# A change to a kernel

A Trainium2 kernel in raw Bass. Each change is traced through the code before it is run; then its result is given, and at the end why.

## The inputs

From the reference program:

~~~python
kernel_name = 'mk_adj_preln_d1_adj_r2_a7cd4d'
_drawn_inputs = setup_inputs
def setup_inputs(seed: int=0):
    np.random.seed(seed)
    _w = jnp.asarray
    def _rec_inputs():
        import jax
        import jax.numpy as jnp
        _gk = jax.random.key(seed)
        x = -9.806e-05 + 1 * jax.random.normal(jax.random.fold_in(_gk, 1), (8192, 128), jnp.float32)
        _a = jax.random.bernoulli(jax.random.fold_in(_gk, 2), 0.000488281, (8192, 8192))
        _a = jnp.logical_or(_a, jnp.eye(8192, dtype=bool))
        _af = _a.astype(jnp.float32)
        adj = _af
        return (x, adj)
    x, adj = _rec_inputs()
    def _L0_gnn_setup():
        import jax, jax.numpy as jnp
        import numpy as np
        N, F_IN, HEADS, F_OUT = (2048, 128, 4, 32)
        DENSITY = 0.05
        key = jax.random.key(seed)
        k_x, k_adj, k_w, k_as, k_ad, k_b = jax.random.split(key, 6)
        x = jax.random.normal(k_x, (N, F_IN), dtype=jnp.float32)
        adj = (jax.random.uniform(k_adj, (N, N)) < DENSITY).astype(jnp.float32)
        adj = jnp.maximum(adj, jnp.eye(N, dtype=jnp.float32))
        weight = jax.random.normal(k_w, (HEADS * F_OUT, F_IN), dtype=jnp.float32) * 0.1
        att_src = jax.random.normal(k_as, (1, HEADS, F_OUT), dtype=jnp.float32) * 0.1
        att_dst = jax.random.normal(k_ad, (1, HEADS, F_OUT), dtype=jnp.float32) * 0.1
        bias = jax.random.normal(k_b, (HEADS * F_OUT,), dtype=jnp.float32) * 0.1
        return {'x': x, 'adj_matrix': adj, 'weight': weight, 'att_src': att_src, 'att_dst': att_dst, 'bias': bias}
    _L0_gnn_all = _L0_gnn_setup()
    _L0_gnn_in = {k: v for k, v in _L0_gnn_all.items() if k in ('weight', 'att_src', 'att_dst', 'bias')}
    del _L0_gnn_all
    return {'x': x, 'adj': adj, 'L0_gnn_weight': _L0_gnn_in['weight'], 'L0_gnn_att_src': _L0_gnn_in['att_src'], 'L0_gnn_att_dst': _L0_gnn_in['att_dst'], 'L0_gnn_bias': _L0_gnn_in['bias']}
def setup_inputs(seed=0):
    import zlib
    import numpy as np
    out = dict(_drawn_inputs(seed))
    spreads = {}
    factors = {}
    for name, (base, spread) in spreads.items():
        noise = np.random.default_rng([zlib.crc32(name.encode()), seed]).standard_normal(out[name].shape)
        drawn = base * np.exp(spread * noise) if base else spread * noise
        out[name] = jnp.asarray(drawn.astype(out[name].dtype))
    for name, factor in factors.items():
        out[name] = (out[name] * factor).astype(out[name].dtype)
    return out
~~~

## The kernel

This version passes the check below. Parts that the changes do not touch are left out, as marked.

~~~python
from contextlib import ExitStack
import concourse.bass as bass
from concourse import mybir
F32 = mybir.dt.float32
BF16 = mybir.dt.bfloat16
U16 = mybir.dt.uint16
U32 = mybir.dt.uint32
I32 = mybir.dt.int32
ALU = mybir.AluOpType
ACT = mybir.ActivationFunctionType
AX_X = mybir.AxisListType.X
P = 128
HEADS = 4
EPS = 1e-5
SLOPE = 0.2
PACK = 16
GPT = P // PACK
TOP = 8
SLOTS = 2 * TOP
BITS = 3
BLOCKS = 6
EDGES = BLOCKS * P
PAIR = 2
LEAST = 2.0 ** -126
BIAS_EXP = 127
MANTISSA = 23
class Steps:
    def __init__(self, sem, total, q):
        self.sem, self.total, self.base, self.n = sem, total, q * total, 0
    def mark(self, instruction):
        instruction.then_inc(self.sem, 1)
        self.n += 1
        return self.n
    def wait(self, engine, n=None):
        engine.wait_ge(self.sem, self.base + (self.n if n is None else n))
def const_layout(n_codes):
    widths = [("before", P), ("slot", SLOTS), ("edge_of", BLOCKS), ("pack", GPT)]
    at, cols = 0, {}
    for name, w in widths:
        cols[name] = (at, at + w)
        at += w
    return cols, at
def gat_kernel(nc, x, adj, weight, att_src, att_dst, bias, eye, consts, edges, masks, out, force_dense=False):
    N, F = x.shape
    T = N // P
    PAIRS = T // PAIR
    FO = F // HEADS
    HC = FO + 1
    VAL = HEADS * HC
    ROW = VAL + HEADS
    EXT = F + 2 * HEADS
    CODES = N // PACK
    PG = 4
    GROUPS = T // PG
    RING = 8
    CHUNKS = RING // PAIR
    CT = T // CHUNKS
    NB = PAIR * BLOCKS
    C_OFF = SLOTS
    C_DST = C_OFF + 1
    C_HOT = C_DST + HEADS
    LW = C_HOT + P
    DC = 8
    DCHUNKS = T // DC
    assert CODES == 512 and LW * 3 <= 512
    cols, n_const = const_layout(CODES)
    table = nc.dram_tensor("node_table", (N, ROW), F32, kind="Internal").ap()
    with ExitStack() as ctx:
        def sb(name, shape, dt=F32):
            return ctx.enter_context(nc.sbuf_tensor(name, shape, dt))
        def psum(name, shape, dt=F32):
            return ctx.enter_context(nc.psum_tensor(name, shape, dt))
        def sem(name):
            return ctx.enter_context(nc.semaphore(name))
        ring = sb("ring", [P, RING, CT, PAIR * P])
        x_all = sb("x_all", [P, T, F])
        const_sb = sb("const_sb", [P, n_const])
        edge_no_sb = sb("edge_no_sb", [P, EDGES], U16)
        edge_no = edge_no_sb[:, :]
        mask_sb = sb("mask_sb", [P, 2], U32)
        pack_w = sb("pack_w", [P, GPT], BF16)
        att_col = sb("att_col", [P, 2])
        alpha_dst = sb("alpha_dst", [P, T, HEADS])
# ... lines 84 to 96 left out
        lists = sb("lists", [P, 2, PAIR, LW])
# ... lines 98 to 104 left out
        edge_rows = sb("edge_rows", [P, 2, NB, LW])
# ... lines 106 to 111 left out
        gathered = sb("gathered", [P, 2, NB, ROW])
        logit = sb("logit", [P, NB, HEADS])
        tau = sb("tau", [P, NB, HEADS])
        rden = sb("rden", [P, PAIR, HEADS])
        z_out = sb("z_out", [P, PAIR, F])
        over = sb("over", [P, 5])
        over_any = sb("over_any", [P, 1])
        flag = sb("flag", [P, 1], I32)
        stats = edge_rows[:, 0, 0:3, :].rearrange("p a b -> p (a b)")[:, 0:T * 6].rearrange("p (t s) -> p t s", s=6)
        moments = edge_rows[:, 0, 3, 0:2 * T].rearrange("p (t s) -> p t s", s=2)
        rstd = edge_rows[:, 0, 4, 0:T]
        var_eps = edge_rows[:, 0, 5, 0:T]
        rstd_sq = edge_rows[:, 0, 6, 0:T]
        x_norm = of_target[:, :, 0:PG * P].rearrange("p u (a f) -> p u a f", f=F)
        spare = edge_rows[:, 1].rearrange("p a b -> p (a b)")
        h_T = spare[:, 0:2 * PG * P].rearrange("p (u n) -> p u n", u=2)
        w_sb = spare[:, 1024:1024 + F]
        w_ext = spare[:, 1152:1152 + EXT]
        att_block = spare[:, 1288:1288 + 2 * HEADS]
        bias_sb = spare[:, 1296:1296 + F]
        ident = lists[:, 0, 0, C_HOT:LW]
        ones = of_target[:, 0, 0:P]
        table_rows = gathered[:, :, 0:PG, :]
        ring_flat = ring[:, :, :, :].rearrange("p a b c -> p (a b c)")
        at = [0]
        def carve(*shape):
            n = 1
            for s in shape:
                n *= s
            ap = ring_flat[:, at[0]:at[0] + n]
            at[0] += n
            names = "abcd"[:len(shape)]
            if len(shape) == 1:
                return ap
            return ap.rearrange(f"p ({' '.join(names)}) -> p {' '.join(names)}", **dict(zip(names, shape)))
# ... lines 147 to 155 left out
        ps_codes = psum("ps_codes", [P, 2, PAIR, CODES])
        ps_edge = psum("ps_edge", [P, 2, 512])
        ps_sum = psum("ps_sum", [P, 512])
        ps_misc = psum("ps_misc", [P, 512])
        def edge_view(ap):
            return ap[:, :, 0:3 * LW].rearrange("p k (b c) -> p k b c", c=LW)
        names = """waits_held consts_in att_zeroed att_ready pack_ready ones_ready projection_ready projection_kept
            moments_ready root_ready root_done rstd_ready normed turned relued projected rows_kept rows_in0 rows_in1
            gather_zeroed over_zeroed
            ring_free packed codes_free decode degree_ready offset_done lists_done
            first_found of_target_ready edges_spread edges_kept
            place_steps idx_ready idx_used gathered0 gathered1 logit_added logit_ready tau_ready tau_masked weighted summed
            rden_ready z_scaled z_ready z_stored
            over_ready over_summed flag_ready
            d_adj0 d_adj1 d_src0 d_src1 d_diag_ready d_dst_done d_dst_kept d_logit d_exp d_tau_ready d_product d_added
            d_rden_ready d_z_scaled d_z_ready d_z_stored d_z_free""".split()
        S = {n: sem(n) for n in names}
        ring_in = [sem(f"ring_in{k}") for k in range(RING)]
        ring_used = [sem(f"ring_used{k}") for k in range(RING)]
        N_CONST_DMAS = 13
        block = ctx.enter_context(nc.Block())
        before = const_sb[:, cols["before"][0]:cols["before"][1]]
        slot_no = const_sb[:, cols["slot"][0]:cols["slot"][1]]
        edge_of = const_sb[:, cols["edge_of"][0]:cols["edge_of"][1]]
        pack_f = const_sb[:, cols["pack"][0]:cols["pack"][1]]
        def lagged(i, u, lag):
            n = u - lag
            return i + n // 2, n % 2
        def waited(engine):
            engine.sem_inc(S["waits_held"], 1)
        def slots(engine, slot, first, last, even_from, even_to):
            for s in range(first, even_from):
                slot(s // 2, s % 2, s)
            with engine.Fori(even_from // 2, even_to // 2) as i:
                for u in range(2):
                    slot(i, u, None)
            for s in range(even_to, last):
                slot(s // 2, s % 2, s)
        @block.sync
        def _(sp):
            for u in range(2):
                for b in range(PAIR):
                    sp.dma_start(lists[:, u, b, C_HOT:LW], eye).then_inc(S["consts_in"], 16)
            sp.dma_start(const_sb[:, :], consts).then_inc(S["consts_in"], 16)
            sp.dma_start(edge_no, edges).then_inc(S["consts_in"], 16)
            sp.dma_start(mask_sb[:, :], masks).then_inc(S["consts_in"], 16)
            sp.dma_start(w_sb, weight).then_inc(S["consts_in"], 16)
            sp.dma_start(att_col[:, 0:1], att_src.rearrange("a h f -> (h f) a")).then_inc(S["consts_in"], 16)
            sp.dma_start(att_col[:, 1:2], att_dst.rearrange("a h f -> (h f) a")).then_inc(S["consts_in"], 16)
            sp.dma_start(bias_sb, bias.rearrange("(a f) -> a f", a=1).to_broadcast([P, F])
                         ).then_inc(S["consts_in"], 16)
            for half in range(2):
                rows = slice(half * T // 2, (half + 1) * T // 2)
                sp.dma_start(x_all[:, rows, :], x.rearrange("(t p) f -> p t f", p=P)[:, rows, :]
                             ).then_inc(S["consts_in"], 16)
            with sp.Fori(0, PAIRS // 2) as i:
                for k in range(RING):
                    u, c = k // CHUNKS, k % CHUNKS
                    sp.wait_ge(ring_used[k], i + 1)
                    sp.dma_start(ring[:, k], adj[c * CT * P:(c + 1) * CT * P, bass.ds((2 * i + u) * PAIR * P, PAIR * P)]
                                 .rearrange("(t p) m -> p t m", p=P)).then_inc(ring_in[k], 16)
            sp.wait_ge(S["z_stored"], 16 * PAIRS)
            sp.wait_ge(S["flag_ready"], 1)
            with sp.If(sp.value_load(flag[0:1, 0:1], min_val=0, max_val=P * 5) > 0):
                with sp.Fori(0, T) as m:
                    for c in range(DCHUNKS):
                        sp.wait_ge(S["d_product"], m * DCHUNKS + (c if c > 1 else 1))
                        sp.dma_start(d_adj[:, c % 2], adj[c * DC * P:(c + 1) * DC * P, bass.ds(m * P, P)]
                                     .rearrange("(t p) m -> p t m", p=P)).then_inc(S[f"d_adj{c % 2}"], 16)
                        sp.dma_start(d_src[:, c % 2], table[c * DC * P:(c + 1) * DC * P, :]
                                     .rearrange("(t p) c -> p t c", p=P)).then_inc(S[f"d_src{c % 2}"], 16)
                    sp.wait_ge(S["d_z_ready"], m + 1)
                    sp.dma_start(out[bass.ds(m * P, P), :], d_z).then_inc(S["d_z_stored"], 16)
                    sp.wait_ge(S["d_z_stored"], m * 16 + 16)
                    sp.sem_inc(S["d_z_free"], 1)
        @block.gpsimd
        def _(pool):
            for k in range(RING):
                pool.sem_inc(ring_used[k], 1)
            pool.wait_ge(S["normed"], GROUPS)
            nc.gpsimd.tensor_tensor(x_all[:, :, :], x_all[:, :, :],
                                    bias_sb.unsqueeze(1).to_broadcast([P, T, F]), ALU.add
                                    ).then_inc(S["gather_zeroed"], 1)
            pool.wait_ge(S["rows_in0"], 16 * GROUPS // 2)
            pool.wait_ge(S["rows_in1"], 16 * GROUPS // 2)
            nc.gpsimd.memset(gathered[:, :, :, :], 0.0).then_inc(S["gather_zeroed"], 1)
            pool.wait_ge(S["gather_zeroed"], 2)
            with pool.Fori(0, PAIRS // 2) as i:
                for u in range(2):
                    q = 2 * i + u
                    pool.wait_ge(S["idx_ready"], q + 1)
                    pool.wait_ge(S["summed"], q + 1)
                    waited(pool)
                    for b in range(NB):
                        pool.indirect_dma_start(gathered[:, u, b, :], None, table[:, :],
                                                bass.IndirectOffsetOnAxis(src_idx[:, u, b:b + 1], 0),
                                                bounds_check=N - 1, oob_is_err=False
                                                ).then_inc(S[f"gathered{u}"], 16)
        @block.tensor
        def _(pe):
            pe.sem_inc(S["summed"], 2)
            pe.sem_inc(S["d_product"], 1)
            pe.wait_ge(S["consts_in"], 16 * N_CONST_DMAS)
            pe.wait_ge(S["att_ready"], 1)
            pe.transpose(ps_misc[:, 0:F], w_sb, ident)
            pe.matmul(ps_misc[:, F:EXT], w_sb, att_block, start=True, stop=True
                      ).then_inc(S["projection_ready"], 1)
            turned_at = [ps_sum, ps_misc]
            def turn(g, u):
                pe.wait_ge(S["normed"], g + 1)
                pe.wait_ge(S["relued"], g + 1)
                for a in range(PG):
                    last = pe.transpose(turned_at[u][:, a * P:(a + 1) * P], x_norm[:, u, a, :], ident)
                last.then_inc(S["turned"], 1)
            def project(g, u):
                pe.wait_ge(S["relued"], g + 3)
                pe.wait_ge(S["rows_kept"], g + 1)
                for a in range(PG):
                    last = pe.matmul(ps_edge[:, a // 2, (a % 2) * EXT:(a % 2 + 1) * EXT], h_T[:, u, a * P:(a + 1) * P],
                                     w_ext, start=True, stop=True)
                last.then_inc(S["projected"], 1)
            pe.wait_ge(S["projection_kept"], 1)
            turn(0, 0)
            with pe.Fori(0, GROUPS // 2 - 1) as i:
                turn(2 * i + 1, 1)
                project(2 * i, 0)
                turn(2 * i + 2, 0)
                project(2 * i + 1, 1)
            turn(GROUPS - 1, 1)
            project(GROUPS - 2, 0)
            project(GROUPS - 1, 1)
            pe.wait_ge(S["rows_kept"], GROUPS + 1)
            def pack(i, u, c):
                q = 2 * i + u
                if c == 0:
                    pe.wait_ge(S["codes_free"], q + 1)
                k = u * CHUNKS + c
                pe.wait_ge(ring_in[k], 16 * i + 16)
                halves = ring[:, k].rearrange("p t m -> p (t m)").bitcast(BF16).rearrange(
                    "p (t b m e) -> p t b m e", b=PAIR, m=P, e=2)
                for b in range(PAIR):
                    for t in range(CT):
                        at_code = (c * CT + t) * GPT
                        last = pe.matmul(ps_codes[:, u, b, at_code:at_code + GPT], halves[:, t, b, :, 1],
                                         pack_w[:, :], start=True, stop=True)
                last.then_inc(ring_used[k], 1)
            def offsets(i, u):
                q = 2 * i + u
                pe.wait_ge(S["degree_ready"], q + 1)
                pe.wait_ge(S["lists_done"], q + 1)
                pe.matmul(ps_misc[:, 0:PAIR], before, degree[:, :], start=True, stop=True
                          ).then_inc(S["offset_done"], 1)
            def spread(i, u):
                q = 2 * i + u
                for b in range(PAIR):
                    pe.wait_ge(S["of_target_ready"], 2 * q + (b + 1))
                    pe.wait_ge(S["edges_kept"], 2 * q + (b + 1))
                    for e in range(BLOCKS):
                        last = pe.matmul(ps_edge[:, e // 3, (e % 3) * LW:(e % 3 + 1) * LW],
                                         of_target[:, b, e * P:(e + 1) * P], lists[:, u, b, :], start=True, stop=True)
                    last.then_inc(S["edges_spread"], 1)
            def sum_edges(i, u):
                q = 2 * i + u
                pe.wait_ge(S["weighted"], q + 1)
                pe.wait_ge(S["z_scaled"], q + 1)
                for b in range(PAIR):
                    for e in range(BLOCKS):
                        n = b * BLOCKS + e
                        last = pe.matmul(ps_sum[:, b * VAL:(b + 1) * VAL], edge_rows[:, u, n, C_HOT:LW],
                                         gathered[:, u, n, 0:VAL], start=(e == 0), stop=(e == BLOCKS - 1))
                last.then_inc(S["summed"], 1)
            for c in range(CHUNKS):
                pack(0, 0, c)
            def slot(i, u, s):
                nxt, three = lagged(i, u, -1), lagged(i, u, 2)
                more, body, back = (s is None or s + 1 < PAIRS), (s is None or s < PAIRS), (s is None or s >= 2)
                for c in range(CHUNKS):
                    if more:
                        pack(*nxt, c)
                    if c == 1 and body:
                        offsets(i, u)
                    if c == 2 and back:
                        sum_edges(*three)
                if body:
                    spread(i, u)
            slots(pe, slot, 0, PAIRS + 2, 2, PAIRS - 2)
            pe.wait_ge(S["over_ready"], 1)
            pe.wait_ge(S["ones_ready"], 1)
            pe.matmul(ps_misc[:, 0:5], ones, over[:, :], start=True, stop=True).then_inc(S["over_summed"], 1)
            pe.wait_ge(S["flag_ready"], 1)
            with pe.If(pe.value_load(flag[0:1, 0:1], min_val=0, max_val=P * 5) > 0):
                with pe.Fori(0, T) as m:
# ... lines 348 to 350 left out
                    for c in range(DCHUNKS):
# ... lines 352 to 354 left out
                        for h in range(HEADS):
                            for t in range(DC):
                                last = pe.matmul(ps_sum[:, h * HC:(h + 1) * HC], d_tau[:, t, h, :],
                                                 d_src[:, c % 2, t, h * HC:(h + 1) * HC],
                                                 start=(t == 0), stop=(t == DC - 1))
                        last.then_inc(S["d_product"], 1)
        @block.scalar
        def _(act):
            act.sem_inc(S["relued"], 2)
            act.sem_inc(S["edges_kept"], 1)
            act.wait_ge(S["projection_ready"], 1)
            nc.scalar.copy(w_ext, ps_misc[:, 0:EXT]).then_inc(S["projection_kept"], 1)
            act.wait_ge(S["root_ready"], 1)
            nc.scalar.activation(rstd, var_eps, ACT.Sqrt).then_inc(S["root_done"], 1)
            turned_at = [ps_sum, ps_misc]
            with act.Fori(0, GROUPS // 2) as i:
                for u in range(2):
                    g = 2 * i + u
                    act.wait_ge(S["turned"], g + 1)
                    act.wait_ge(S["projected"], g + 1)
                    nc.scalar.activation(h_T[:, u, :], turned_at[u][:, :], ACT.Relu).then_inc(S["relued"], 1)
                    act.wait_ge(S["rows_kept"], g + 2)
                    act.dma_start(table[bass.ds(g * PG * P, PG * P), :].rearrange("(a p) c -> p a c", p=P),
                                  table_rows[:, u]).then_inc(S[f"rows_in{u}"], 16)
            act.wait_ge(S["gather_zeroed"], 2)
            def keep_edges(i, u):
                q = 2 * i + u
                act.wait_ge(S["summed"], q + 1)
                for b in range(PAIR):
                    act.wait_ge(S["edges_spread"], 2 * q + (b + 1))
                    nc.scalar.copy(edge_rows[:, u, b * BLOCKS:(b + 1) * BLOCKS, :].rearrange("p (k b) c -> p k b c", k=2),
                                   edge_view(ps_edge)).then_inc(S["edges_kept"], 1)
            def exponentials(i, u):
                q = 2 * i + u
                act.wait_ge(S["logit_ready"], q + 1)
                nc.scalar.activation(tau[:, :, :], logit[:, :, :], ACT.Exp).then_inc(S["tau_ready"], 1)
            def store(i, u):
                q = 2 * i + u
                act.wait_ge(S["z_ready"], q + 1)
                act.dma_start(out[bass.ds(q * PAIR * P, PAIR * P), :].rearrange("(b p) f -> p b f", p=P)
                              if not isinstance(q, int) else
                              out[q * PAIR * P:(q + 1) * PAIR * P, :].rearrange("(b p) f -> p b f", p=P),
                              z_out[:, :, :]).then_inc(S["z_stored"], 16)
            def slot(i, u, s):
                if s is None or 2 <= s < PAIRS + 2:
                    exponentials(*lagged(i, u, 2))
                if s is None or s < PAIRS:
                    keep_edges(i, u)
                if s is None or s >= 3:
                    store(*lagged(i, u, 3))
            slots(act, slot, 0, PAIRS + 3, 4, PAIRS)
            act.wait_ge(S["flag_ready"], 1)
            with act.If(act.value_load(flag[0:1, 0:1], min_val=0, max_val=P * 5) > 0):
                with act.Fori(0, T) as m:
                    for c in range(DCHUNKS):
                        act.wait_ge(S["d_logit"], 2 * (m * DCHUNKS + c) + 2)
                        nc.scalar.activation(d_tau_flat, d_tau_flat, ACT.Exp).then_inc(S["d_exp"], 1)
        @block.vector
        def _(dve):
            dve.sem_inc(S["rows_kept"], 1)
            dve.sem_inc(S["projected"], 2)
            dve.sem_inc(S["codes_free"], 2)
            dve.sem_inc(S["lists_done"], 1)
            dve.sem_inc(S["z_scaled"], 1)
            dve.sem_inc(S["d_added"], 1)
            dve.sem_inc(S["d_z_free"], 1)
            v = nc.vector
            v.memset(att_block, 0.0).then_inc(S["att_zeroed"], 1)
            dve.wait_ge(S["att_zeroed"], 1)
            dve.wait_ge(S["consts_in"], 16 * N_CONST_DMAS)
            for h in range(HEADS):
                for k in range(2):
                    last = v.tensor_copy(att_block[FO * h:FO * (h + 1), k * HEADS + h:k * HEADS + h + 1],
                                         att_col[FO * h:FO * (h + 1), k:k + 1])
            last.then_inc(S["att_ready"], 1)
            v.tensor_copy(pack_w[:, :], pack_f)
            v.memset(over[:, :], 0.0)
            v.memset(over_slots[:, :], 0.0)
            v.memset(over_lists[:, :], 0.0)
            v.memset(least_degree[:, :], 1.0)
            v.memset(over_bits[:, :, :], 0.0)
            v.memset(over_edges[:, :], 0.0).then_inc(S["over_zeroed"], 1)
            for t in range(T):
                last = v.bn_stats(stats[:, t, :], x_all[:, t, :])
            last.then_inc(S["moments_ready"], 1)
            dve.wait_ge(S["moments_ready"], 1)
            for t in range(T):
                last = v.bn_aggr(moments[:, t, :], stats[:, t, :])
            last.then_inc(S["moments_ready"], 1)
            dve.wait_ge(S["moments_ready"], 2)
            v.tensor_scalar(var_eps, moments[:, :, 1], EPS, None, ALU.add).then_inc(S["root_ready"], 1)
            dve.wait_ge(S["root_done"], 1)
            r = Steps(S["rstd_ready"], 5, 0)
            r.mark(v.reciprocal(rstd, rstd))
            r.wait(dve)
            r.mark(v.tensor_tensor(rstd_sq, rstd, rstd, ALU.mult))
            r.wait(dve)
            r.mark(v.tensor_tensor(rstd_sq, rstd_sq, var_eps, ALU.mult))
            r.wait(dve)
            r.mark(v.tensor_scalar(rstd_sq, rstd_sq, -0.5, 1.5, ALU.mult, ALU.add))
            r.wait(dve)
            r.mark(v.tensor_tensor(rstd, rstd, rstd_sq, ALU.mult))
            r.wait(dve)
            v.memset(table_rows, 1.0)
            def normalise(g, u):
                for a in range(PG):
                    t = g * PG + a
                    one = (lambda ap: ap[:, bass.ds(t, 1)]) if not isinstance(t, int) else (lambda ap: ap[:, t:t + 1])
                    last = v.tensor_scalar(x_norm[:, u, a, :], one(x_all[:, :, :]).rearrange("p a f -> p (a f)"),
                                           one(moments[:, :, 0]), one(rstd), ALU.subtract, ALU.mult)
                last.then_inc(S["normed"], 1)
            def keep_rows(g, u):
                for k in range(2):
                    got = ps_edge[:, k, 0:2 * EXT].rearrange("p (a c) -> p a c", c=EXT)
                    rows = table_rows[:, u, 2 * k:2 * k + 2, :]
                    v.tensor_copy(rows[:, :, 0:VAL].rearrange("p a (h c) -> p a h c", c=HC)[:, :, :, 0:FO],
                                  got[:, :, 0:F].rearrange("p a (h c) -> p a h c", c=FO))
                    v.tensor_copy(rows[:, :, VAL:ROW], got[:, :, F:F + HEADS])
                    at_tile = g * PG + 2 * k
                    dst = alpha_dst[:, bass.ds(at_tile, 2), :] if not isinstance(g, int) else alpha_dst[:, at_tile:at_tile + 2, :]
                    last = v.tensor_copy(dst, got[:, :, F + HEADS:EXT])
                last.then_inc(S["rows_kept"], 1)
            for g in range(2):
                normalise(g, g)
            for g in range(GROUPS):
                u = g % 2
                dve.wait_ge(S["projected"], g + 3)
                if g >= 2:
                    dve.wait_ge(S[f"rows_in{u}"], 16 * (g // 2))
                keep_rows(g, u)
                if g + 2 < GROUPS:
                    normalise(g + 2, u)
            dve.wait_ge(S["over_zeroed"], 1)
            E_STEPS = 25
            def extract(i, u):
                q = 2 * i + u
                st = Steps(S["decode"], E_STEPS, q)
                for k in range(CHUNKS):
                    dve.wait_ge(ring_used[u * CHUNKS + k], i + 2)
                dve.wait_ge(S["edges_spread"], 2 * q - 2) if not isinstance(q, int) or q >= 2 else None
                both = range(PAIR)
                codes = [ps_codes[:, u, b, :] for b in both]
# ... lines 497 to 499 left out
                for b in both:
                    st.mark(v.max(first[b], codes[b]))
                st.wait(dve)
                waited(dve)
                for b in both:
                    st.mark(v.max_index(top_at[:, b, 0:TOP], first[b], codes[b]))
                for b in both:
                    last = v.match_replace(codes_left[:, b, :], first[b], codes[b], 0.0)
                last.then_inc(S["codes_free"], 1)
                dve.wait_ge(S["codes_free"], q + 3)
                waited(dve)
                for b in both:
                    st.mark(v.max(second[b], codes_left[:, b, :]))
                st.wait(dve)
                waited(dve)
                for b in both:
# ... lines 516 to 609 left out
            def logits(i, u):
                q = 2 * i + u
                dve.wait_ge(S[f"gathered{u}"], i * (16 * NB) + 16 * NB)
                v.tensor_tensor(logit[:, :, :], gathered[:, u, :, VAL:ROW], edge_rows[:, u, :, C_DST:C_DST + HEADS],
                                ALU.add).then_inc(S["logit_added"], 1)
                dve.wait_ge(S["logit_added"], q + 1)
                v.scalar_tensor_tensor(logit[:, :, :], logit[:, :, :], SLOPE, logit[:, :, :], ALU.mult, ALU.max
                                       ).then_inc(S["logit_ready"], 1)
            def weigh(i, u):
                q = 2 * i + u
                dve.wait_ge(S["tau_ready"], q + 1)
                v.tensor_tensor(tau[:, :, :], tau[:, :, :], is_edge[:, u, :].unsqueeze(2).to_broadcast([P, NB, HEADS]),
                                ALU.mult).then_inc(S["tau_masked"], 1)
                dve.wait_ge(S["tau_masked"], q + 1)
                rows = gathered[:, u, :, 0:VAL].rearrange("p e (h c) -> p e h c", c=HC)
                v.tensor_tensor(rows, rows, tau[:, :, :].unsqueeze(3).to_broadcast([P, NB, HEADS, HC]), ALU.mult
                                ).then_inc(S["weighted"], 1)
            def finish(i, u):
                q = 2 * i + u
                dve.wait_ge(S["summed"], q + 3)
                sums = ps_sum[:, 0:PAIR * VAL].rearrange("p (b h c) -> p b h c", b=PAIR, c=HC)
                v.tensor_scalar(rden[:, :, :], sums[:, :, :, FO], LEAST, None, ALU.max).then_inc(S["rden_ready"], 1)
                dve.wait_ge(S["rden_ready"], 2 * q + 1)
                v.reciprocal(rden[:, :, :], rden[:, :, :]).then_inc(S["rden_ready"], 1)
                if not isinstance(q, int) or q >= 1:
                    dve.wait_ge(S["z_stored"], q * 16)
                dve.wait_ge(S["rden_ready"], 2 * q + 2)
                v.tensor_tensor(z_out[:, :, :].rearrange("p b (h c) -> p b h c", c=FO), sums[:, :, :, 0:FO],
                                rden[:, :, :].unsqueeze(3).to_broadcast([P, PAIR, HEADS, FO]), ALU.mult
                                ).then_inc(S["z_scaled"], 1)
                dve.wait_ge(S["z_scaled"], q + 2)
                at_tile = q * PAIR
                xs = x_all[:, bass.ds(at_tile, PAIR), :] if not isinstance(q, int) else x_all[:, at_tile:at_tile + PAIR, :]
                v.tensor_tensor(z_out[:, :, :], z_out[:, :, :], xs, ALU.add).then_inc(S["z_ready"], 1)
            def slot(i, u, s):
                if s is None or s < PAIRS:
                    extract(i, u)
                if s is None or 1 <= s < PAIRS + 1:
                    pick_sources(*lagged(i, u, 1))
                if s is None or 2 <= s < PAIRS + 2:
                    logits(*lagged(i, u, 2))
                if s is None or s < PAIRS:
                    list_edges(i, u)
                if s is None or 2 <= s < PAIRS + 2:
                    weigh(*lagged(i, u, 2))
                if s is None or s >= 3:
                    finish(*lagged(i, u, 3))
            dve.wait_ge(S["gather_zeroed"], 2)
            slots(dve, slot, 0, PAIRS + 3, 4, PAIRS)
            v.tensor_reduce(over[:, 0:1], over_slots[:, :], AX_X, ALU.max)
            v.tensor_reduce(over[:, 1:2], over_bits[:, :, :].rearrange("p b s -> p (b s)"), AX_X, ALU.max)
            v.tensor_reduce(over[:, 2:3], over_lists[:, :], AX_X, ALU.max)
            v.tensor_reduce(over[:, 3:4], over_edges[:, :], AX_X, ALU.max)
            v.tensor_reduce(over[:, 4:5], least_degree[:, :], AX_X, ALU.min).then_inc(S["over_zeroed"], 1)
            v.memset(ones, 1.0).then_inc(S["ones_ready"], 1)
            dve.wait_ge(S["over_zeroed"], 2)
            v.tensor_scalar(over[:, 0:3], over[:, 0:3], 0.0, None, ALU.is_gt)
# ... lines 667 to 669 left out
            dve.wait_ge(S["over_summed"], 1)
            v.tensor_reduce(over_any[:, :], ps_misc[:, 0:5], AX_X, ALU.add).then_inc(S["over_zeroed"], 1)
            dve.wait_ge(S["over_zeroed"], 3)
            v.tensor_copy(flag[:, :], over_any[:, :]).then_inc(S["flag_ready"], 1)
            dve.wait_ge(S["flag_ready"], 1)
            with dve.If(dve.value_load(flag[0:1, 0:1], min_val=0, max_val=P * 5) > 0):
                with dve.Fori(0, T) as m:
                    v.tensor_tensor(d_diag, ident.unsqueeze(1).to_broadcast([P, HEADS, P]),
                                    alpha_dst[:, bass.ds(m, 1), :].rearrange("p a h -> p (a h)").unsqueeze(2)
                                    .to_broadcast([P, HEADS, P]), ALU.mult).then_inc(S["d_diag_ready"], 1)
                    v.memset(d_acc, 0.0)
                    dve.wait_ge(S["d_dst_done"], m + 1)
# ... lines 682 to 709 left out
def kernel(x, adj, L0_gnn_weight, L0_gnn_att_src, L0_gnn_att_dst, L0_gnn_bias):
# ... lines 711 to 715 left out
    consts = np.zeros((P, n_const), np.float32)
    eye = np.eye(P, dtype=np.float32)
    consts[:, slice(*cols["before"])] = p[:, None] < p[None, :]
    edges = np.tile(np.arange(EDGES, dtype=np.uint16), (P, 1))
# ... lines 720 to 722 left out
    masks = np.zeros((P, 2), np.uint32)
# ... lines 724 to 728 left out
    for name, a in host.items():
        a = np.ascontiguousarray(a)
        arrays[f"in_{name}"] = a
        args.append(nc.dram_tensor(f"in_{name}", a.shape, mybir.dt.from_np(a.dtype), kind="ExternalInput").ap())
    out = nc.dram_tensor("out", x.shape, mybir.dt.float32, kind="ExternalOutput").ap()
# ... lines 734 to 736 left out
~~~

## The check

Each version is built for the chip and then run in the instruction-level simulator with its race detector on. The run must end, and the outputs must be finite and agree with the reference within bounds. A version can fail by a data race, a semaphore race, a deadlock, NaN or inf, wrong values, a read of memory that it has not written, or a refusal by the build. The simulator fills memory that was never written with NaN and refuses most reads of bytes that still belong to an earlier tile.

## Change 1, to the kernel above

~~~diff
--- before.py
+++ after.py
@@ -62,6 +62,7 @@
     LW = C_HOT + P
     DC = 8
     DCHUNKS = T // DC
+    X_PARTS = 4
     assert CODES == 512 and LW * 3 <= 512
     cols, n_const = const_layout(CODES)
     table = nc.dram_tensor("node_table", (N, ROW), F32, kind="Internal").ap()
@@ -118,10 +119,7 @@
         over_any = sb("over_any", [P, 1])
         flag = sb("flag", [P, 1], I32)
         stats = edge_rows[:, 0, 0:3, :].rearrange("p a b -> p (a b)")[:, 0:T * 6].rearrange("p (t s) -> p t s", s=6)
-        moments = edge_rows[:, 0, 3, 0:2 * T].rearrange("p (t s) -> p t s", s=2)
-        rstd = edge_rows[:, 0, 4, 0:T]
-        var_eps = edge_rows[:, 0, 5, 0:T]
-        rstd_sq = edge_rows[:, 0, 6, 0:T]
+        mean, mean_gap, rstd, var_eps, rstd_sq = (edge_rows[:, 0, 3 + k, 0:T] for k in range(5))
         x_norm = of_target[:, :, 0:PG * P].rearrange("p u (a f) -> p u a f", f=F)
         spare = edge_rows[:, 1].rearrange("p a b -> p (a b)")
         h_T = spare[:, 0:2 * PG * P].rearrange("p (u n) -> p u n", u=2)
@@ -159,8 +157,8 @@
         ps_misc = psum("ps_misc", [P, 512])
         def edge_view(ap):
             return ap[:, :, 0:3 * LW].rearrange("p k (b c) -> p k b c", c=LW)
-        names = """waits_held consts_in att_zeroed att_ready pack_ready ones_ready projection_ready projection_kept
-            moments_ready root_ready root_done rstd_ready normed turned relued projected rows_kept rows_in0 rows_in1
+        names = """waits_held weights_in consts_in att_zeroed att_ready pack_ready ones_ready projection_ready projection_kept
+            moments_ready root_ready root_done rstd_ready biased halves_kept rows_free normed turned relued projected rows_kept rows_in0 rows_in1
             gather_zeroed over_zeroed
             ring_free packed codes_free decode degree_ready offset_done lists_done
             first_found of_target_ready edges_spread edges_kept
@@ -172,12 +170,23 @@
         S = {n: sem(n) for n in names}
         ring_in = [sem(f"ring_in{k}") for k in range(RING)]
         ring_used = [sem(f"ring_used{k}") for k in range(RING)]
-        N_CONST_DMAS = 13
+        x_in = [sem(f"x_in{k}") for k in range(X_PARTS)]
+        N_WEIGHT_DMAS = 4
+        N_CONST_DMAS = 7
         block = ctx.enter_context(nc.Block())
         before = const_sb[:, cols["before"][0]:cols["before"][1]]
         slot_no = const_sb[:, cols["slot"][0]:cols["slot"][1]]
         edge_of = const_sb[:, cols["edge_of"][0]:cols["edge_of"][1]]
         pack_f = const_sb[:, cols["pack"][0]:cols["pack"][1]]
+        def keep_half(copy, g, u, k):
+            got = ps_edge[:, k, 0:2 * EXT].rearrange("p (a c) -> p a c", c=EXT)
+            rows = table_rows[:, u, 2 * k:2 * k + 2, :]
+            copy(rows[:, :, 0:VAL].rearrange("p a (h c) -> p a h c", c=HC)[:, :, :, 0:FO],
+                 got[:, :, 0:F].rearrange("p a (h c) -> p a h c", c=FO))
+            copy(rows[:, :, VAL:ROW], got[:, :, F:F + HEADS])
+            at_tile = g * PG + 2 * k
+            dst = alpha_dst[:, at_tile:at_tile + 2, :] if isinstance(g, int) else alpha_dst[:, bass.ds(at_tile, 2), :]
+            return copy(dst, got[:, :, F + HEADS:EXT])
         def lagged(i, u, lag):
             n = u - lag
             return i + n // 2, n % 2
@@ -193,21 +202,10 @@
                 slot(s // 2, s % 2, s)
         @block.sync
         def _(sp):
-            for u in range(2):
-                for b in range(PAIR):
-                    sp.dma_start(lists[:, u, b, C_HOT:LW], eye).then_inc(S["consts_in"], 16)
-            sp.dma_start(const_sb[:, :], consts).then_inc(S["consts_in"], 16)
-            sp.dma_start(edge_no, edges).then_inc(S["consts_in"], 16)
-            sp.dma_start(mask_sb[:, :], masks).then_inc(S["consts_in"], 16)
-            sp.dma_start(w_sb, weight).then_inc(S["consts_in"], 16)
-            sp.dma_start(att_col[:, 0:1], att_src.rearrange("a h f -> (h f) a")).then_inc(S["consts_in"], 16)
-            sp.dma_start(att_col[:, 1:2], att_dst.rearrange("a h f -> (h f) a")).then_inc(S["consts_in"], 16)
-            sp.dma_start(bias_sb, bias.rearrange("(a f) -> a f", a=1).to_broadcast([P, F])
-                         ).then_inc(S["consts_in"], 16)
-            for half in range(2):
-                rows = slice(half * T // 2, (half + 1) * T // 2)
-                sp.dma_start(x_all[:, rows, :], x.rearrange("(t p) f -> p t f", p=P)[:, rows, :]
-                             ).then_inc(S["consts_in"], 16)
+            for k in range(X_PARTS):
+                tiles = slice(k * T // X_PARTS, (k + 1) * T // X_PARTS)
+                sp.dma_start(x_all[:, tiles, :], x.rearrange("(t p) f -> p t f", p=P)[:, tiles, :]
+                             ).then_inc(x_in[k], 16)
             with sp.Fori(0, PAIRS // 2) as i:
                 for k in range(RING):
                     u, c = k // CHUNKS, k % CHUNKS
@@ -232,14 +230,22 @@
         def _(pool):
             for k in range(RING):
                 pool.sem_inc(ring_used[k], 1)
-            pool.wait_ge(S["normed"], GROUPS)
-            nc.gpsimd.tensor_tensor(x_all[:, :, :], x_all[:, :, :],
-                                    bias_sb.unsqueeze(1).to_broadcast([P, T, F]), ALU.add
-                                    ).then_inc(S["gather_zeroed"], 1)
+            nc.gpsimd.memset(gathered[:, :, PG:NB, :], 0.0).then_inc(S["gather_zeroed"], 1)
+            pool.wait_ge(S["consts_in"], 16 * N_CONST_DMAS)
+            with pool.Fori(0, GROUPS // 2) as i:
+                for u in range(2):
+                    g = 2 * i + u
+                    pool.wait_ge(S["normed"], g + 1)
+                    xs = x_all[:, bass.ds(g * PG, PG), :]
+                    nc.gpsimd.tensor_tensor(xs, xs, bias_sb.unsqueeze(1).to_broadcast([P, PG, F]), ALU.add
+                                            ).then_inc(S["biased"], 1)
+                    pool.wait_ge(S["rows_kept"], g + 2)
+                    pool.wait_ge(S["halves_kept"], g + 2)
+                    pool.dma_start(table[bass.ds(g * PG * P, PG * P), :].rearrange("(a p) c -> p a c", p=P),
+                                   table_rows[:, u]).then_inc(S[f"rows_in{u}"], 16)
+            pool.wait_ge(S["gather_zeroed"], 1)
             pool.wait_ge(S["rows_in0"], 16 * GROUPS // 2)
             pool.wait_ge(S["rows_in1"], 16 * GROUPS // 2)
-            nc.gpsimd.memset(gathered[:, :, :, :], 0.0).then_inc(S["gather_zeroed"], 1)
-            pool.wait_ge(S["gather_zeroed"], 2)
             with pool.Fori(0, PAIRS // 2) as i:
                 for u in range(2):
                     q = 2 * i + u
@@ -255,7 +261,7 @@
         def _(pe):
             pe.sem_inc(S["summed"], 2)
             pe.sem_inc(S["d_product"], 1)
-            pe.wait_ge(S["consts_in"], 16 * N_CONST_DMAS)
+            pe.wait_ge(S["weights_in"], 16 * N_WEIGHT_DMAS)
             pe.wait_ge(S["att_ready"], 1)
             pe.transpose(ps_misc[:, 0:F], w_sb, ident)
             pe.matmul(ps_misc[:, F:EXT], w_sb, att_block, start=True, stop=True
@@ -270,21 +276,11 @@
             def project(g, u):
                 pe.wait_ge(S["relued"], g + 3)
                 pe.wait_ge(S["rows_kept"], g + 1)
+                pe.wait_ge(S["halves_kept"], g + 1)
                 for a in range(PG):
                     last = pe.matmul(ps_edge[:, a // 2, (a % 2) * EXT:(a % 2 + 1) * EXT], h_T[:, u, a * P:(a + 1) * P],
                                      w_ext, start=True, stop=True)
                 last.then_inc(S["projected"], 1)
-            pe.wait_ge(S["projection_kept"], 1)
-            turn(0, 0)
-            with pe.Fori(0, GROUPS // 2 - 1) as i:
-                turn(2 * i + 1, 1)
-                project(2 * i, 0)
-                turn(2 * i + 2, 0)
-                project(2 * i + 1, 1)
-            turn(GROUPS - 1, 1)
-            project(GROUPS - 2, 0)
-            project(GROUPS - 1, 1)
-            pe.wait_ge(S["rows_kept"], GROUPS + 1)
             def pack(i, u, c):
                 q = 2 * i + u
                 if c == 0:
@@ -324,8 +320,21 @@
                         last = pe.matmul(ps_sum[:, b * VAL:(b + 1) * VAL], edge_rows[:, u, n, C_HOT:LW],
                                          gathered[:, u, n, 0:VAL], start=(e == 0), stop=(e == BLOCKS - 1))
                 last.then_inc(S["summed"], 1)
+            pe.wait_ge(S["pack_ready"], 1)
             for c in range(CHUNKS):
                 pack(0, 0, c)
+            pe.wait_ge(S["projection_kept"], 1)
+            turn(0, 0)
+            with pe.Fori(0, GROUPS // 2 - 1) as i:
+                turn(2 * i + 1, 1)
+                project(2 * i, 0)
+                turn(2 * i + 2, 0)
+                project(2 * i + 1, 1)
+            turn(GROUPS - 1, 1)
+            project(GROUPS - 2, 0)
+            project(GROUPS - 1, 1)
+            pe.wait_ge(S["rows_kept"], GROUPS + 1)
+            pe.wait_ge(S["halves_kept"], GROUPS + 1)
             def slot(i, u, s):
                 nxt, three = lagged(i, u, -1), lagged(i, u, 2)
                 more, body, back = (s is None or s + 1 < PAIRS), (s is None or s < PAIRS), (s is None or s >= 2)
@@ -361,11 +370,25 @@
         @block.scalar
         def _(act):
             act.sem_inc(S["relued"], 2)
+            act.dma_start(lists[:, 0, 0, C_HOT:LW], eye).then_inc(S["weights_in"], 16)
+            act.dma_start(w_sb, weight).then_inc(S["weights_in"], 16)
+            act.dma_start(att_col[:, 0:1], att_src.rearrange("a h f -> (h f) a")).then_inc(S["weights_in"], 16)
+            act.dma_start(att_col[:, 1:2], att_dst.rearrange("a h f -> (h f) a")).then_inc(S["weights_in"], 16)
+            act.dma_start(const_sb[:, :], consts).then_inc(S["consts_in"], 16)
+            act.dma_start(edge_no, edges).then_inc(S["consts_in"], 16)
+            act.dma_start(mask_sb[:, :], masks).then_inc(S["consts_in"], 16)
+            act.dma_start(bias_sb, bias.rearrange("(a f) -> a f", a=1).to_broadcast([P, F])
+                          ).then_inc(S["consts_in"], 16)
+            for u in range(2):
+                for b in range(PAIR):
+                    if (u, b) != (0, 0):
+                        act.dma_start(lists[:, u, b, C_HOT:LW], eye).then_inc(S["consts_in"], 16)
             act.sem_inc(S["edges_kept"], 1)
+            act.sem_inc(S["halves_kept"], 1)
             act.wait_ge(S["projection_ready"], 1)
             nc.scalar.copy(w_ext, ps_misc[:, 0:EXT]).then_inc(S["projection_kept"], 1)
             act.wait_ge(S["root_ready"], 1)
-            nc.scalar.activation(rstd, var_eps, ACT.Sqrt).then_inc(S["root_done"], 1)
+            nc.scalar.activation(rstd, rstd, ACT.Sqrt).then_inc(S["root_done"], 1)
             turned_at = [ps_sum, ps_misc]
             with act.Fori(0, GROUPS // 2) as i:
                 for u in range(2):
@@ -373,10 +396,11 @@
                     act.wait_ge(S["turned"], g + 1)
                     act.wait_ge(S["projected"], g + 1)
                     nc.scalar.activation(h_T[:, u, :], turned_at[u][:, :], ACT.Relu).then_inc(S["relued"], 1)
-                    act.wait_ge(S["rows_kept"], g + 2)
-                    act.dma_start(table[bass.ds(g * PG * P, PG * P), :].rearrange("(a p) c -> p a c", p=P),
-                                  table_rows[:, u]).then_inc(S[f"rows_in{u}"], 16)
-            act.wait_ge(S["gather_zeroed"], 2)
+                    act.wait_ge(S["projected"], g + 3)
+                    act.wait_ge(S["rows_free"], g + 1)
+                    keep_half(nc.scalar.copy, g, u, 0).then_inc(S["halves_kept"], 1)
+            act.wait_ge(S["biased"], GROUPS)
+            act.wait_ge(S["rows_kept"], GROUPS + 1)
             def keep_edges(i, u):
                 q = 2 * i + u
                 act.wait_ge(S["summed"], q + 1)
@@ -421,28 +445,40 @@
             v = nc.vector
             v.memset(att_block, 0.0).then_inc(S["att_zeroed"], 1)
             dve.wait_ge(S["att_zeroed"], 1)
-            dve.wait_ge(S["consts_in"], 16 * N_CONST_DMAS)
+            dve.wait_ge(S["weights_in"], 16 * N_WEIGHT_DMAS)
             for h in range(HEADS):
                 for k in range(2):
                     last = v.tensor_copy(att_block[FO * h:FO * (h + 1), k * HEADS + h:k * HEADS + h + 1],
                                          att_col[FO * h:FO * (h + 1), k:k + 1])
             last.then_inc(S["att_ready"], 1)
-            v.tensor_copy(pack_w[:, :], pack_f)
             v.memset(over[:, :], 0.0)
             v.memset(over_slots[:, :], 0.0)
             v.memset(over_lists[:, :], 0.0)
             v.memset(least_degree[:, :], 1.0)
             v.memset(over_bits[:, :, :], 0.0)
             v.memset(over_edges[:, :], 0.0).then_inc(S["over_zeroed"], 1)
-            for t in range(T):
-                last = v.bn_stats(stats[:, t, :], x_all[:, t, :])
-            last.then_inc(S["moments_ready"], 1)
-            dve.wait_ge(S["moments_ready"], 1)
-            for t in range(T):
-                last = v.bn_aggr(moments[:, t, :], stats[:, t, :])
-            last.then_inc(S["moments_ready"], 1)
-            dve.wait_ge(S["moments_ready"], 2)
-            v.tensor_scalar(var_eps, moments[:, :, 1], EPS, None, ALU.add).then_inc(S["root_ready"], 1)
+            v.memset(table_rows, 1.0)
+            for k in range(X_PARTS):
+                dve.wait_ge(x_in[k], 16)
+                for t in range(k * T // X_PARTS, (k + 1) * T // X_PARTS):
+                    last = v.bn_stats(stats[:, t, :], x_all[:, t, :])
+            m = Steps(S["moments_ready"], 6, 0)
+            m.mark(last)
+            m.wait(dve)
+            mean_even, mean_odd, dev_even, dev_odd = (stats[:, :, k] for k in (1, 4, 2, 5))
+            m.mark(v.tensor_tensor(mean_gap, mean_even, mean_odd, ALU.subtract))
+            v.tensor_tensor(mean, mean_even, mean_odd, ALU.add)
+            m.mark(v.tensor_tensor(var_eps, dev_even, dev_odd, ALU.add))
+            m.wait(dve)
+            m.mark(v.tensor_tensor(mean_gap, mean_gap, mean_gap, ALU.mult))
+            v.tensor_scalar(mean, mean, 0.5, None, ALU.mult)
+            m.mark(v.tensor_scalar(var_eps, var_eps, 1.0 / F, EPS, ALU.mult, ALU.add))
+            m.wait(dve)
+            m.mark(v.scalar_tensor_tensor(var_eps, mean_gap, 0.25, var_eps, ALU.mult, ALU.add))
+            m.wait(dve)
+            v.tensor_copy(rstd, var_eps).then_inc(S["root_ready"], 1)
+            dve.wait_ge(S["consts_in"], 16 * N_CONST_DMAS)
+            v.tensor_copy(pack_w[:, :], pack_f).then_inc(S["pack_ready"], 1)
             dve.wait_ge(S["root_done"], 1)
             r = Steps(S["rstd_ready"], 5, 0)
             r.mark(v.reciprocal(rstd, rstd))
@@ -455,32 +491,24 @@
             r.wait(dve)
             r.mark(v.tensor_tensor(rstd, rstd, rstd_sq, ALU.mult))
             r.wait(dve)
-            v.memset(table_rows, 1.0)
             def normalise(g, u):
                 for a in range(PG):
                     t = g * PG + a
                     one = (lambda ap: ap[:, bass.ds(t, 1)]) if not isinstance(t, int) else (lambda ap: ap[:, t:t + 1])
                     last = v.tensor_scalar(x_norm[:, u, a, :], one(x_all[:, :, :]).rearrange("p a f -> p (a f)"),
-                                           one(moments[:, :, 0]), one(rstd), ALU.subtract, ALU.mult)
+                                           one(mean), one(rstd), ALU.subtract, ALU.mult)
                 last.then_inc(S["normed"], 1)
             def keep_rows(g, u):
-                for k in range(2):
-                    got = ps_edge[:, k, 0:2 * EXT].rearrange("p (a c) -> p a c", c=EXT)
-                    rows = table_rows[:, u, 2 * k:2 * k + 2, :]
-                    v.tensor_copy(rows[:, :, 0:VAL].rearrange("p a (h c) -> p a h c", c=HC)[:, :, :, 0:FO],
-                                  got[:, :, 0:F].rearrange("p a (h c) -> p a h c", c=FO))
-                    v.tensor_copy(rows[:, :, VAL:ROW], got[:, :, F:F + HEADS])
-                    at_tile = g * PG + 2 * k
-                    dst = alpha_dst[:, bass.ds(at_tile, 2), :] if not isinstance(g, int) else alpha_dst[:, at_tile:at_tile + 2, :]
-                    last = v.tensor_copy(dst, got[:, :, F + HEADS:EXT])
-                last.then_inc(S["rows_kept"], 1)
+                keep_half(v.tensor_copy, g, u, 1).then_inc(S["rows_kept"], 1)
             for g in range(2):
                 normalise(g, g)
+            dve.sem_inc(S["rows_free"], 2)
             for g in range(GROUPS):
                 u = g % 2
                 dve.wait_ge(S["projected"], g + 3)
                 if g >= 2:
                     dve.wait_ge(S[f"rows_in{u}"], 16 * (g // 2))
+                    dve.sem_inc(S["rows_free"], 1)
                 keep_rows(g, u)
                 if g + 2 < GROUPS:
                     normalise(g + 2, u)
@@ -654,7 +682,7 @@
                     weigh(*lagged(i, u, 2))
                 if s is None or s >= 3:
                     finish(*lagged(i, u, 3))
-            dve.wait_ge(S["gather_zeroed"], 2)
+            dve.wait_ge(S["biased"], GROUPS)
             slots(dve, slot, 0, PAIRS + 3, 4, PAIRS)
             v.tensor_reduce(over[:, 0:1], over_slots[:, :], AX_X, ALU.max)
             v.tensor_reduce(over[:, 1:2], over_bits[:, :, :].rearrange("p b s -> p (b s)"), AX_X, ALU.max)
~~~

### Trace

1. The hunks in order.
- X_PARTS = 4 is added.
- `moments` is replaced by `mean, mean_gap, rstd, var_eps, rstd_sq` in rows 3..7 of `edge_rows[:, 0]`.
- Semaphores weights_in, biased, halves_kept, rows_free and x_in[4] are added; N_WEIGHT_DMAS = 4, N_CONST_DMAS = 7.
- `keep_half(copy, g, u, k)` moves half a group from `ps_edge` bank k to `table_rows` and `alpha_dst`.
- SP: x (four parts) and adj remain. ACT issues the constant loads.
- Pool: memset of `gathered[:, :, PG:NB, :]`, bias add by group, table DMAs.
- PE: waits weights_in; `project` also waits halves_kept; `pack(0,0,c)` moves ahead of the projection.
- ACT: Sqrt in place on `rstd`; copies half 0; waits biased and rows_kept.
- DVE: moments by hand, earlier `table_rows` memset, half 1 only, rows_free, biased.

2. Sizes. T=64, GROUPS=16, LW=16+1+4+128=149, ROW=136, EXT=136, NB=12. `stats` takes 384 of 3*149=447 columns. Five rows 3..7 of 64 columns fit within 12 rows of 149. Spare: `h_T` 0..1023, `w_sb` 1024..1151, `w_ext` 1152..1287, `att_block` to 1295, `bias_sb` 1296..1423, out of 1788. No overlap.

3. Constant counts. weights_in: eye into `lists[:,0,0]`, `w_sb`, two `att_col` loads: 4. consts_in: consts, edges, masks, bias and three eyes: 7. PE needs only `w_sb`, `ident` and `att_block` (att_ready) first. Who covers PE's later read of `before` and the other eyes? DVE waits consts_in in full, then increments pack_ready, which PE awaits. Pool waits consts_in itself before `bias_sb`. Closed.

4. Moments. `m.mark(last)` gives 1, and in-order DVE completion covers the earlier bn_stats. Marks: gap 2, var_eps sum 3, with the unmarked `mean` sum between them, so wait 3 covers it. Then gap squared 4, `mean*0.5` unmarked, var_eps scaled 5, wait 5; the scalar_tensor_tensor is 6, wait 6; then the copy to `rstd`. The total is 6, as declared. Each operand read has its writer behind a wait. The arithmetic: with columns 2 and 5 as count times variance of the two halves, variance is (d_e+d_o)/128 + 0.25*gap² and mean is half the sum. The Trainium skill does not say what bn_stats puts in its six columns. Read that way, the formulas are the exact combination for two halves of 64.

5. Root. ACT runs Sqrt on `rstd` after root_ready, carried by the copy; DVE waits root_done before the reciprocal. `var_eps` survives for the Newton step, which still multiplies rstd² by var_eps. Closed.

6. Start-up cycle? PE: weights_in, att_ready, projection, then pack_ready and ring_in. DVE reaches pack_ready after x_in, the moments and consts_in, none of which needs PE beyond nothing at all. ACT needs projection_ready, issued before PE blocks. SP's first ring loads need `ring_used[k]` >= 1, which Pool increments first. codes_free begins at 2 and `pack(0,0,0)` needs 1. No cycle.

7. Does early packing collide? It writes `ps_codes[:, 0]`, its own banks (4 for codes, 2 edge, 1 sum, 1 misc: 8). `turn` and `project` use the other four. `ps_misc` still holds the projection meanwhile, and `turn(0,0)` follows `wait_ge(S["projection_kept"], 1)`. Nothing printed in the projection phase writes `ring`, and its loads already ran then before the change.

8. Projection loop, first trips. relued starts 2, projected 2, rows_kept 1, halves_kept 1, rows_free 2.
- turn(0) normed>=1; turn(1) normed>=2, relued>=2. ACT relu(0) makes relued 3. project(0) needs relued 3, rows_kept 1, halves_kept 1; projected becomes 3.
- ACT waits projected>=3 and rows_free>=1, copies half 0, halves_kept 2. DVE copies half 1, rows_kept 2, then normalise(2), normed 3.
- turn(2) needs normed 3 and relued 3: met. ACT relu(1) needs turned 2 and projected 2: met, relued 4. project(1) needs relued 4, rows_kept 2, halves_kept 2: met.

9. Group 2. project(2) needs relued 5; ACT relu(2) needs turned 3, projected 3. Then DVE at g=2 waits projected 5 and rows_in0>=16, which Pool's DMA for g=0 supplies once rows_kept 2 and halves_kept 2 hold. Then rows_free becomes 3, exactly ACT's g+1. Pool at g=2 needs normed 3, reached after keep_rows(0). Last trip, g=15: projected reaches 18, relued 18, rows_kept and halves_kept 17, matching the closing waits. No deadlock.

10. PSUM and `table_rows` hazards. ACT reads `ps_edge` bank 0 and DVE bank 1, so the two readers avoid the collision that the Trainium skill's PSUM page describes for two engines in one bank and quadrant. PE rewrites both only after both counts reach g+1. ACT's rewrite of `table_rows[:, u, 0:2]` is behind rows_free, which DVE raises after waiting rows_in. Is the initial rows_free 2 a false signal for the memset, being a sequencer increment? DVE earlier waited on bn_stats issued after that memset, so it had completed.

11. Two rows_in0 DMAs in flight? Pool's g=2 DMA needs rows_kept 4, which follows DVE's rows_in0>=16. One at a time, so 16 means landed, in line with the Trainium skill's DMA page. The DMA issued from Pool neither casts nor transposes.

12. `x_all`. Pool adds bias to group g after normed>=g+1; bn_stats and normalise of that group are finished. DVE's `finish` comes after biased>=16. Pool's operands are SBUF only.

13. `gathered`. Pool's memset of rows 4..11 is disjoint from DVE's memset of rows 0..3. Rows 0..3 now keep table rows instead of zeros. Can a skipped gather bring NaN? They hold finite values: 1.0, features, attention terms. `weigh` multiplies tau by `is_edge`, so stale finite rows get weight 0, the same treatment later pairs' stale rows receive. Indirect DMAs follow gather_zeroed>=1 and both rows_in>=128; DVE reads only after gathered{u}. Every printed wait for gather_zeroed 2 is gone.

14. `alpha_dst`. biased 16 is raised before Pool waits for halves_kept 17, so is ACT's last half (tiles 60, 61) ordered with DVE? The lines of `list_edges` are left out. Those tiles belong to pair 30, and before it `logits` of earlier pairs waits on gathers issued after Pool's halves_kept 17. Tiles 0 and 1 reach DVE through rows_in0. Closed.

15. Reuse of `edge_rows`. ACT's `keep_edges` overwrites mean, rstd, `h_T` and `bias_sb`. ACT waits biased 16 (bias reads over) and rows_kept 17 (normalise and project over). `of_target` reuse by DVE follows projected 18, hence turn(15). PE's spread into `ps_edge` follows halves_kept 17. ACT's copy of the features uses four-dimensional patterns, as `keep_edges` does.

16. Weighing. No step leaves a fault. The riskiest access is ACT's write of `table_rows` under Pool's outgoing DMA, closed by `dve.sem_inc(S["rows_free"], 1)` after the rows_in wait. The bn_stats layout and the left-out lines are the remaining doubt. The forecast is a pass.

Verdict before the run: it passes the check (chance of passing: 86 in 100).

### Result

The version passed the check.

## Why change 1 passed

A near version failed with a data race:

~~~text
PsumBankConflict: PSUM bank conflict (core 0): Activation READ(ps_edge) and the earlier DVE READ(ps_edge) both use PSUM bank 4, partitions 0-31, and nothing orders them: the earlier instruction is DVE instruction #104 and engine Activation is only synchronized with DVE instructions through #102.
Prior Instruction I-2201 : DVE TensorCopy out=[dt.float32@alpha_dst_set:[[256, 128], [1, 8]]] in=[dt.float32@ps_edge_set+132:[[1024, 128], [136, 2], [1, 4]]] 
[cut]
~~~

From that version to this one:

~~~diff
--- before.py
+++ after.py
@@ -179,4 +179,13 @@
         edge_of = const_sb[:, cols["edge_of"][0]:cols["edge_of"][1]]
         pack_f = const_sb[:, cols["pack"][0]:cols["pack"][1]]
+        def keep_half(copy, g, u, k):
+            got = ps_edge[:, k, 0:2 * EXT].rearrange("p (a c) -> p a c", c=EXT)
+            rows = table_rows[:, u, 2 * k:2 * k + 2, :]
+            copy(rows[:, :, 0:VAL].rearrange("p a (h c) -> p a h c", c=HC)[:, :, :, 0:FO],
+                 got[:, :, 0:F].rearrange("p a (h c) -> p a h c", c=FO))
+            copy(rows[:, :, VAL:ROW], got[:, :, F:F + HEADS])
+            at_tile = g * PG + 2 * k
+            dst = alpha_dst[:, at_tile:at_tile + 2, :] if isinstance(g, int) else alpha_dst[:, bass.ds(at_tile, 2), :]
+            return copy(dst, got[:, :, F + HEADS:EXT])
         def lagged(i, u, lag):
             n = u - lag
@@ -390,7 +399,5 @@
                     act.wait_ge(S["projected"], g + 3)
                     act.wait_ge(S["rows_free"], g + 1)
-                    nc.scalar.copy(table_rows[:, u, 0:2, 0:VAL].rearrange("p a (h c) -> p a h c", c=HC)[:, :, :, 0:FO],
-                                   ps_edge[:, 0, 0:2 * EXT].rearrange("p (a c) -> p a c", c=EXT)[:, :, 0:F]
-                                   .rearrange("p a (h c) -> p a h c", c=FO)).then_inc(S["halves_kept"], 1)
+                    keep_half(nc.scalar.copy, g, u, 0).then_inc(S["halves_kept"], 1)
             act.wait_ge(S["biased"], GROUPS)
             act.wait_ge(S["rows_kept"], GROUPS + 1)
@@ -493,15 +500,5 @@
                 last.then_inc(S["normed"], 1)
             def keep_rows(g, u):
-                for k in range(2):
-                    got = ps_edge[:, k, 0:2 * EXT].rearrange("p (a c) -> p a c", c=EXT)
-                    rows = table_rows[:, u, 2 * k:2 * k + 2, :]
-                    if k == 1:
-                        v.tensor_copy(rows[:, :, 0:VAL].rearrange("p a (h c) -> p a h c", c=HC)[:, :, :, 0:FO],
-                                      got[:, :, 0:F].rearrange("p a (h c) -> p a h c", c=FO))
-                    v.tensor_copy(rows[:, :, VAL:ROW], got[:, :, F:F + HEADS])
-                    at_tile = g * PG + 2 * k
-                    dst = alpha_dst[:, bass.ds(at_tile, 2), :] if not isinstance(g, int) else alpha_dst[:, at_tile:at_tile + 2, :]
-                    last = v.tensor_copy(dst, got[:, :, F + HEADS:EXT])
-                last.then_inc(S["rows_kept"], 1)
+                keep_half(v.tensor_copy, g, u, 1).then_inc(S["rows_kept"], 1)
             for g in range(2):
                 normalise(g, g)
~~~

The riskiest spot is `ps_edge` in the projection, which ScalarE and VectorE now both evacuate with nothing ordering one against the other. For a group's `ps_edge` each waits for PE's `projected`; ACT's further wait on `rows_free` is met before DVE copies that group, and DVE's on `rows_in` is for the table DMA of group g-2, issued after ACT's copy of group g-2 and not of group g, so they do not order the two copies. What keeps it right is the bank split: `keep_half(nc.scalar.copy, g, u, 0)` reads only `ps_edge[:, 0]`, and `keep_half(v.tensor_copy, g, u, 1)` reads only `ps_edge[:, 1]`. Each index is 512 fp32, one 2 KiB bank. PE rewrites both only after `rows_kept` and `halves_kept` reach g+1.

In the near version ACT copied the features of half 0, while DVE's `for k in range(2)` still copied `rows[:, :, VAL:ROW]` and the `alpha_dst` columns for k = 0 as well. The message names that: a DVE TensorCopy into `alpha_dst` from `ps_edge_set+132`, columns 132 to 135 and 268 to 271 of the first bank, unordered with an Activation read of `ps_edge`, both in PSUM bank 4.

The deciding rule is in the message and on the Trainium skill's PSUM page alike: two engines in one bank and quadrant collide, two reads included; the page adds that disjoint columns of the bank collide too. The skill reports the hardware error and wrong read data on trn2; the near version itself was not run on a chip. Before the change DVE alone read `ps_edge` in this phase.

The trace in hindsight. The forecast was right. Step 10 decided it: "ACT reads `ps_edge` bank 0 and DVE bank 1".

Step 14 holds: DVE's `dve.wait_ge(S["biased"], GROUPS)` does not cover ACT's last half, since Pool raises `biased` before it waits for `halves_kept`, and the gathers give the ordering that the step names. 

Step 4 rested on a guess about the columns of bn_stats; the pass supports it in the simulator. Step 14 rested on the left-out `list_edges`; the pass found no race there.

To carry over. When PSUM evacuation is divided between ScalarE and VectorE with no wait between them, check that every copy, the small side columns included, is divided by bank (or quadrant), since disjoint columns of one bank still collide.
